# A change to a kernel

A Trainium2 kernel in Tile for eight cores. Each change is traced through the code before it is run; then its result is given, and at the end why.

## The inputs

From the reference program:

~~~python
kernel_name = 'mk_adj_preln_d1_adj_256_ff77d3'
def setup_float32(seed: int = 0):
    np.random.seed(seed)
    _w = jnp.asarray
    def _rec_inputs():
        import jax
        import jax.numpy as jnp
        _gk = jax.random.key(0)
        x = 7.22e-05 + 1 * jax.random.normal(jax.random.fold_in(_gk, 1), (64, 256, 256), jnp.float32)
        _a = jax.random.bernoulli(jax.random.fold_in(_gk, 2), 0.0625, (64, 256, 256))
        _a = jnp.logical_or(_a, jnp.swapaxes(_a, -1, -2))
        _a = jnp.logical_or(_a, jnp.eye(256, dtype=bool))
        _af = _a.astype(jnp.float32)
        adj = _af
        return x, adj
    x, adj = _rec_inputs()
    def _L0_gnn_setup():
        import jax, jax.numpy as jnp
        import numpy as np
        from jax import lax
        DIM = 256
        EPS = 1e-05
        def _bn(h, g, b, m, v):
            scale = g / jnp.sqrt(v + EPS)
            return h * scale[None, :, None] + (b - m * scale)[None, :, None]
        def _conv1d(h, w, pad):
            return lax.conv_general_dilated(h, w, window_strides=(1,), padding=[(pad, pad)], dimension_numbers=('NCH', 'OIH', 'NCH'))
        key = jax.random.key(0)
        ks = jax.random.split(key, 16)
        bs, n, d = (16, 2048, DIM)
        s = 0.05
        return {'x': jax.random.normal(ks[0], (bs, n, d), jnp.float32), 'mask': jnp.ones((bs, n, n), jnp.float32), 'w_se': jax.random.normal(ks[1], (3, d), jnp.float32) * s, 'b_se': jnp.zeros((3,), jnp.float32), 'conv1_w': jax.random.normal(ks[2], (d, d, 1), jnp.float32) * s, 'bn1_g': jnp.ones((d,), jnp.float32), 'bn1_b': jnp.zeros((d,), jnp.float32), 'bn1_m': jnp.zeros((d,), jnp.float32), 'bn1_v': jnp.ones((d,), jnp.float32), 'conv2_w': jax.random.normal(ks[3], (d, d, 17), jnp.float32) * s, 'bn2_g': jnp.ones((d,), jnp.float32), 'bn2_b': jnp.zeros((d,), jnp.float32), 'bn2_m': jnp.zeros((d,), jnp.float32), 'bn2_v': jnp.ones((d,), jnp.float32), 'w_msg': jax.random.normal(ks[4], (d, d), jnp.float32) * s, 'b_msg': jnp.zeros((d,), jnp.float32), 'w_ih': jax.random.normal(ks[5], (3 * d, 2 * d), jnp.float32) * s, 'b_ih': jnp.zeros((3 * d,), jnp.float32), 'w_hh': jax.random.normal(ks[6], (3 * d, d), jnp.float32) * s, 'b_hh': jnp.zeros((3 * d,), jnp.float32)}
    _L0_gnn_all = _L0_gnn_setup()
    _L0_gnn_in = {k: v for k, v in _L0_gnn_all.items() if k in ('w_se', 'b_se', 'conv1_w', 'bn1_g', 'bn1_b', 'bn1_m', 'bn1_v', 'conv2_w', 'bn2_g', 'bn2_b', 'bn2_m', 'bn2_v', 'w_msg', 'b_msg', 'w_ih', 'b_ih', 'w_hh', 'b_hh', )}
    del _L0_gnn_all
    return {
        "x": x,
        "adj": adj,
        "L0_gnn_w_se": _L0_gnn_in["w_se"],
        "L0_gnn_b_se": _L0_gnn_in["b_se"],
        "L0_gnn_conv1_w": _L0_gnn_in["conv1_w"],
        "L0_gnn_bn1_g": _L0_gnn_in["bn1_g"],
        "L0_gnn_bn1_b": _L0_gnn_in["bn1_b"],
        "L0_gnn_bn1_m": _L0_gnn_in["bn1_m"],
        "L0_gnn_bn1_v": _L0_gnn_in["bn1_v"],
        "L0_gnn_conv2_w": _L0_gnn_in["conv2_w"],
        "L0_gnn_bn2_g": _L0_gnn_in["bn2_g"],
        "L0_gnn_bn2_b": _L0_gnn_in["bn2_b"],
        "L0_gnn_bn2_m": _L0_gnn_in["bn2_m"],
        "L0_gnn_bn2_v": _L0_gnn_in["bn2_v"],
        "L0_gnn_w_msg": _L0_gnn_in["w_msg"],
        "L0_gnn_b_msg": _L0_gnn_in["b_msg"],
        "L0_gnn_w_ih": _L0_gnn_in["w_ih"],
        "L0_gnn_b_ih": _L0_gnn_in["b_ih"],
        "L0_gnn_w_hh": _L0_gnn_in["w_hh"],
        "L0_gnn_b_hh": _L0_gnn_in["b_hh"],
    }
def setup_inputs():
    return {k: jnp.asarray(v).astype(jnp.bfloat16) for k, v in setup_float32(0).items()}
~~~

## The kernel

This version passes the check below.

~~~python
import concourse.bass as bass
import concourse.tile as tile
from concourse import mybir
from concourse.masks import make_identity
from concourse.replica_groups import get_cc_xor_peer_info
BF = mybir.dt.bfloat16
F32 = mybir.dt.float32
ALU = mybir.AluOpType
ACTF = mybir.ActivationFunctionType
ALL = ("core_a", "core_b", "hbm")
EPS = 1e-5
def input_shard_spec():
    return {
        "x": (ALL, None, None),
        "adj": (ALL, None, None),
        "L0_gnn_conv2_w": (ALL, None, None),
    }
def kernel(tc, ins, outs):
    nc = tc.nc
    x, adj = ins["x"], ins["adj"]
    g = {k[len("L0_gnn_"):]: v for k, v in ins.items() if k.startswith("L0_gnn_")}
    out = outs[0]
    NP = 4
    from contextlib import ExitStack
    st = ExitStack()
    const = st.enter_context(tc.sbuf_pool(name="const", bufs=1))
    work = st.enter_context(tc.sbuf_pool(name="work", bufs=2))
    cst = ExitStack()
    psp = st.enter_context(tc.psum_pool(name="psp", bufs=8))
    conv = cst.enter_context(tc.sbuf_pool(name="conv", bufs=1))
    def ps(shape, dt=F32, name="ps"):
        return psp.tile(shape, dt, name=name, tag="ps")
    ev1 = const.tile([128, 256, 18], BF, name="ev1")
    ev2 = [conv.tile([128, 256, 24], BF, name="ev2%d" % i) for i in range(3)]
    pid = nc.sync.partition_id()
    ident = const.tile([128, 128], BF, name="ident")
    make_identity(nc, ident[:])
    xs = [const.tile([128, 4, 256], BF, name="xs%d" % j) for j in range(NP)]
    mk = [const.tile([128, 4, 256], BF, name="mk%d" % j) for j in range(NP)]
    def load_pair(eng, dst, src, j):
        eng.dma_start(out=dst[:].rearrange("k (b a) d -> k b (a d)", b=2), in_=src[2 * j:2 * j + 2].rearrange("b (k a) d -> k b (a d)", a=2))
    c2n = const.tile([96, 258, 17], BF, name="c2n", tag="c2n_xc")
    vb = const.tile([128, 2, 14], BF, name="vb")
    wse = const.tile([128, 2, 4], BF, name="wse")
    epsb = const.tile([128, 1], F32, name="epsb")
    junk = const.tile([128, 1], F32, name="junk")
    signs = const.tile([128, 2, 4], F32, name="signs")
    warm = const.tile([128, 512], BF, name="warm")
    wn1 = const.tile([128, 2, 256], BF, name="wn1")
    wnm = const.tile([128, 2, 256], BF, name="wnm")
    gn = const.tile([32, 3, 768], BF, name="gn")
    one0 = const.tile([128, 128], BF, name="one0")
    bmsg = const.tile([128, 256], BF, name="bmsg")
    bse = const.tile([128, 3], BF, name="bse")
    half = const.tile([128, 4], F32, name="half")
    c1 = conv.tile([128, 2, 2, 3, 8, 70], BF, name="c1")
    dT = conv.tile([128, 2, 2, 3, 8, 70], BF, name="dT")
    dS = conv.tile([128, 2, 2, 3, 8, 70], BF, name="dS")
    dD = conv.tile([128, 2, 2, 3, 8, 70], BF, name="dD")
    FG = const.tile([128, 8, 128], BF, name="FG")
    GT = const.tile([128, 8, 128], BF, name="GT")
    FT = const.tile([128, 8, 128], BF, name="FT")
    v = nc.vector
    v.memset(warm[:], 0.0)
    v.memset(one0[:], 0.0)
    v.memset(epsb[:], EPS)
    for i, c in enumerate((1.0, -1.0, 0.5, -0.5)):
        v.memset(signs[:, :, i:i + 1], c)
    v.memset(half[:], -0.5)
    def load_vec(eng, c, n):
        w = g[n][:].shape[0] // 256
        if w == 1:
            eng.dma_start(out=vb[:, :, c], in_=g[n][:].rearrange("(k p) -> p k", p=128))
        else:
            for q in range(w):
                eng.dma_start(out=vb[:, :, c + q], in_=g[n][256 * q:256 * q + 256].rearrange("(k p) -> p k", p=128))
    def load_filters(eng, j):
        to = c2n[32 * j:32 * j + 32].rearrange("p i t -> p (i t)")[:, 17 - 2 * j:17 - 2 * j + 256 * 17]
        eng.dma_start(out=to, in_=g["conv2_w"][:, :, :].rearrange("o i t -> o (i t)"))
    load_pair(nc.sync, xs[0], x, 0)
    load_filters(nc.scalar, 0)
    load_pair(nc.sync, xs[1], x, 1)
    nc.sync.dma_start(out=wn1[:], in_=g["conv1_w"][:, :, 0].rearrange("(t p) i -> p t i", p=128))
    nc.sync.dma_start(out=wnm[:], in_=g["w_msg"][:, :].rearrange("(t p) i -> p t i", p=128))
    nc.sync.dma_start(out=bmsg[:], in_=g["b_msg"][:].partition_broadcast(128))
    load_vec(nc.sync, 7, "bn2_v")
    nc.sync.dma_start(out=bse[:], in_=g["b_se"][:].partition_broadcast(128))
    load_filters(nc.sync, 1)
    load_filters(nc.sync, 2)
    for i, n in enumerate(["bn2_g", "bn2_b", "bn2_m"]):
        load_vec(nc.sync, 4 + i, n)
    load_pair(nc.sync, xs[2], x, 2)
    for lo, hi, n in ((0, 512, "w_ih"), (512, 768, "w_hh")):
        nc.sync.dma_start(out=gn[:, :, lo:hi], in_=g[n][:, :].rearrange("(g o) k -> o g k", g=3)[bass.ds(pid * 32, 32), :, :])
    load_pair(nc.sync, xs[3], x, 3)
    load_vec(nc.sync, 8, "b_ih")
    load_vec(nc.sync, 11, "b_hh")
    load_pair(nc.sync, mk[0], adj, 0)
    load_pair(nc.sync, mk[1], adj, 1)
    load_pair(nc.sync, mk[2], adj, 2)
    load_pair(nc.sync, mk[3], adj, 3)
    cc = cst.enter_context(tc.collective(
        replica_groups=[list(range(8))],
        shared_outs=[ev1[:]] + [e[:] for e in ev2], sems=4))
    ET = mybir.EngineType
    order = ExitStack()
    order.enter_context(tc.manual_schedule(engines={ET.PE, ET.Activation, ET.DVE, ET.Pool}))
    for i, n in enumerate(["bn1_v", "bn1_g", "bn1_m", "bn1_b"]):
        load_vec(nc.gpsimd, (3, 0, 2, 1)[i], n)
    for c in range(3):
        nc.gpsimd.dma_start(out=wse[:, :, c], in_=g["w_se"][c, :].rearrange("(k p) -> p k", p=128))
    def keep_warm(n):
        pwarm = ps([128, 512], F32, "pwarm")
        for _ in range(n):
            nc.tensor.matmul(pwarm[:], lhsT=one0[:], rhs=warm[:], start=True, stop=True)
    for k in range(2):
        cm = c1[:, k].rearrange("p e x b q -> p (e x b) q")
        v.memset(cm[:, :, 0:2], 0.0)
        v.memset(cm[:, :, 66:70], 0.0)
    v.memset(one0[0:1, :], 1.0)
    v.memset(FG[:], 0.0)
    v.memset(FG[:, :, 12:14], 1.0)
    v.memset(FG[:, :, 46:48], 1.0)
    v.memset(GT[:], 0.0)
    pick = const.tile([96, 2, 4, 32], BF, name="pick")
    pk = nc.gpsimd
    pk.memset(pick[:], 0.0)
    for j in range(3):
        one = ident[32 * j:32 * j + 32, 32 * j:32 * j + 32].unsqueeze(1)
        to = pick[32 * j:32 * j + 32]
        lo, hi = ((0, 3), (1, 2), (1, 4))[j]
        pk.tensor_copy(to[:, 0, lo:hi, :], one.to_broadcast([32, hi - lo, 32]))
        if j == 1:
            pk.tensor_scalar(to[:, 0, 2:3, :], one, -1.0, None, ALU.mult)
    pk.tensor_scalar(pick[:, 1], pick[:, 0], -1.0, None, ALU.mult)
    pm1 = const.tile([32, 4, 32], BF, name="pm1")
    idb = ident[:32, :32].unsqueeze(1)
    v.tensor_copy(pm1[:, 0:3, :], idb.to_broadcast([32, 3, 32]))
    v.tensor_scalar(pm1[:, 3:4, :], idb, -1.0, None, ALU.mult)
    def run(fs):
        for f in fs:
            f()
    LN = {}
    def ln_tiles(j):
        LN[j] = [work.tile(sh, F32, name=n) for sh, n in (([128, 4, 6], "stt"), ([128, 4, 2], "mv"), ([128, 4], "rs"), ([128, 4], "nb"))]
        LN[j].append(work.tile([128, 4, 256], BF, name="hp"))
    def ln_sums(j, ts=range(4)):
        for t in ts:
            v.bn_stats(LN[j][0][:, t, :], xs[j][:, t, :])
    def ln_moments(j):
        stt, mv, rs, nb, hp = LN[j]
        for t in range(4):
            v.bn_aggr(mv[:, t, :], stt[:, t, :])
    def ln_scale(j, act):
        stt, mv, rs, nb, hp = LN[j]
        if act:
            nc.scalar.activation(rs[:], mv[:, :, 1], ACTF.Sqrt, bias=epsb[:])
        else:
            v.tensor_scalar(rs[:], mv[:, :, 1], EPS, None, ALU.add)
            nc.gpsimd.tensor_tensor(rs[:], rs[:], half[:, 0:4], ALU.pow)
    def ln_shift(j):
        stt, mv, rs, nb, hp = LN[j]
        v.reciprocal(rs[:], rs[:])
        v.scalar_tensor_tensor(nb[:], mv[:, :, 0], -1.0, rs[:], ALU.mult, ALU.mult)
    def ln_rows(j, on):
        stt, mv, rs, nb, hp = LN[j]
        for t, e in on:
            if e is nc.scalar:
                e.activation(hp[:, t, :], xs[j][:, t, :], ACTF.Identity, scale=rs[:, t:t + 1], bias=nb[:, t:t + 1])
            else:
                e.tensor_scalar(hp[:, t, :], xs[j][:, t, :], mv[:, t, 0:1], rs[:, t:t + 1], ALU.subtract, ALU.mult)
    def ln_stats(j):
        ln_tiles(j)
        ln_sums(j)
        ln_moments(j)
        ln_scale(j, False)
    def ln_apply(j):
        ln_rows(j, [(t, v) for t in range(4)])
    hT = const.tile([128, 2, 2048], BF, name="hT")
    xn = const.tile([128, 2, 2048], BF, name="xn")
    xc = const.tile([128, 2, 8, 2, 128], BF, name="xc", tag="c2n_xc")
    def h_transpose(j, on=(0, 0)):
        evac = []
        for k in range(2):
            ph = ps([128, 4, 128], BF, "ph")
            for t in range(4):
                nc.tensor.transpose(ph[:, t, :], LN[j][4][:, t, k * 128:(k + 1) * 128], ident[:])
            dst, src = hT[:, k, 512 * j:512 * j + 512], ph[:].rearrange("p t q -> p (t q)")
            if on[k] == 0:
                evac.append(lambda dst=dst, src=src: nc.scalar.activation(dst, src, ACTF.Relu))
            else:
                evac.append(lambda dst=dst, src=src: v.tensor_scalar(dst, src, 0.0, None, ALU.max))
        return evac
    m2 = [conv.tile([128, 32, 2, 4, 3], BF, name="m2%d" % i) for i in range(3)]
    inc2 = []
    pcs = {}
    PLACE = ((slice(0, 3), slice(0, 3)), (slice(1, 3), slice(2, 4)), (slice(1, 4), slice(0, 3)))
    def conv_weights(X, ks=(0, 1)):
        for k in ks:
            pc = ps([128, 4, 3, 32], F32, "pc")
            terms = []
            for b in range(3):
                if X:
                    terms.append((b, slice(0, 4), 96, 6 * b, pick[:, 1]))
                t = 6 * b + (0, 1, -1)[X]
                if X and t >= 0:
                    rows = 64 if t + 4 > 16 else 96
                    terms.append((b, slice(0, 4), rows, t, pick[0:rows, 0]))
                else:
                    terms += [(b, to, 32, t + 2 * i, pm1[:, c, :]) for i, (to, c) in enumerate(PLACE) if t + 2 * i >= 0]
            for n, (b, to, rows, t, rhs) in enumerate(terms):
                nc.tensor.matmul(pc[:, to, b, :], lhsT=c2n[0:rows, 128 * k + 1:128 * k + 129, t], rhs=rhs,
                                 start=n == 0, stop=n == len(terms) - 1, skip_group_check=True)
            pcs[X, k] = pc
    def conv_weights_copy(X, ks=(0, 1), copy=nc.scalar.copy):
        for k in ks:
            copy(m2[X][:, :, k].rearrange("p o i b -> p (i b) o"), pcs[X, k][:].rearrange("p i b o -> p (i b) o"))
    def conv_weights_send(X):
        inc2.append(cc.remote_dma_broadcast_einops(ev2[X][:].rearrange("p (r o) f -> p r (o f)", r=8), m2[X][:].rearrange("p o k i b -> p (o k i b)"), remote_sem=cc.sems[1 + X], repeat="R p f -> S p R f"))
    vec = const.tile([128, 2, 14], F32, name="vec")
    s12 = const.tile([128, 2, 2], F32, name="s12")
    b12 = const.tile([128, 2, 2], F32, name="b12")
    b1, s1, b2, s2 = b12[:, :, 0:1], s12[:, :, 0:1], b12[:, :, 1:2], s12[:, :, 1:2]
    sv = const.tile([128, 2, 4], F32, name="sv")
    brz = const.tile([128, 2, 3], F32, name="brz")
    def vectors_scale(n):
        s, b, w = s12[:, :, n], b12[:, :, n], vb[:, :, 4 * n:4 * n + 4]
        return [lambda: v.reciprocal(s, s),
                lambda: v.tensor_tensor(s, s, w[:, :, 0], ALU.mult),
                lambda: v.tensor_tensor(b, s, w[:, :, 2], ALU.mult),
                lambda: v.tensor_tensor(b, w[:, :, 1], b, ALU.subtract)]
    def vectors_root(n):
        nc.scalar.activation(s12[:, :, n], vb[:, :, 4 * n + 3], ACTF.Sqrt, bias=epsb[:])
    def vectors_rest():
        v.tensor_tensor(sv[:], s2.to_broadcast([128, 2, 4]), signs[:], ALU.mult)
    w1t = const.tile([128, 2, 256], BF, name="w1t")
    wmt = const.tile([128, 2, 256], BF, name="wmt")
    def local_weights(wn, wt, copy):
        pw = ps([128, 2, 256], BF, "pw")
        for k in range(2):
            for o in range(2):
                nc.tensor.transpose(pw[:, k, o * 128:(o + 1) * 128], wn[:, o, k * 128:(k + 1) * 128], ident[:])
        return lambda: copy(wt[:], pw[:])
    m1 = const.tile([128, 32, 6, 3], BF, name="m1")
    inc1 = []
    def gate_weights():
        pg = ps([128, 6, 96], BF, "pg")
        for k in range(6):
            for q in range(3):
                nc.tensor.transpose(pg[:, k, 32 * q:32 * q + 32], gn[:, q, k * 128:(k + 1) * 128], ident[:32, :32])
        pcs["g"] = pg
    def gate_weights_send():
        pg = pcs["g"]
        nc.scalar.copy(m1[:].rearrange("p o k g -> p (k g) o"), pg[:].rearrange("p k (g o) -> p (k g) o", g=3))
        inc1.append(cc.remote_dma_broadcast_einops(ev1[:].rearrange("p (r o) f -> p r (o f)", r=8), m1[:].rearrange("p o k g -> p (o k g)"), remote_sem=cc.sems[0], repeat="R p f -> S p R f"))
    def conv1(j):
        jb = slice(2 * j, 2 * j + 2)
        evac = []
        for o in range(2):
            p1 = ps([128, 512], F32, "p1")
            for k in range(2):
                nc.tensor.matmul(p1[:], lhsT=w1t[:, k, o * 128:(o + 1) * 128], rhs=hT[:, k, 512 * j:512 * j + 512], start=k == 0, stop=k == 1)
            for e in range(2):
                evac.append(lambda o=o, e=e, p1=p1: nc.scalar.activation(
                    c1[:, o, e, 0:2, jb, 2:66], p1[:].rearrange("p (b a q e) -> p e a b q", e=2, a=2, b=2)[:, e], ACTF.Relu, bias=b1[:, o, :], scale=s1[:, o, :]))
        return evac
    CS, SS, DS, TS = (t[:].rearrange("p o e x b q -> p o e x (b q)") for t in (c1, dS, dD, dT))
    def sequence_sums(j, xs_=slice(0, 3), first=True):
        f = slice(140 * j, 140 * j + 139)
        f1 = slice(140 * j + 1, 140 * j + 140)
        cf = CS[:, :, :, :, 140 * j:140 * j + 140]
        ops = [lambda: v.tensor_tensor(cf[:, :, :, 2], cf[:, :, :, 0], cf[:, :, :, 1], ALU.add)] if first else []
        for e, fe in ((0, f), (1, f1)):
            ops.append(lambda e=e, fe=fe: v.tensor_tensor(SS[:, :, e, xs_, f], CS[:, :, 0, xs_, fe], CS[:, :, 1, xs_, f], ALU.add))
        return ops
    def sequence_taps(j):
        f = slice(140 * j, 140 * j + 139)
        f1 = slice(140 * j + 1, 140 * j + 140)
        for e in range(2):
            nc.gpsimd.tensor_tensor(TS[:, :, e, :, f], CS[:, :, e, :, f], CS[:, :, e, :, f1], ALU.subtract)
    def sequence_differences(j, e, pairs=1):
        f = slice(140 * j, 140 * (j + pairs) - 1)
        f1 = slice(140 * j + 1, 140 * (j + pairs))
        if e == 0:
            v.tensor_tensor(DS[:, :, 0, :, f], CS[:, :, 1, :, f], CS[:, :, 0, :, f], ALU.subtract)
        else:
            v.tensor_tensor(DS[:, :, 1, :, f], CS[:, :, 0, :, f1], CS[:, :, 1, :, f], ALU.subtract)
    def sequences(j):
        run(sequence_sums(j))
        sequence_taps(j)
        for e in range(2):
            sequence_differences(j, e)
    MS, SE = {}, {}
    sf = const.tile([128, 8, 3], F32, name="sf")
    def messages(j, bs=(0, 1)):
        if j not in MS:
            MS[j] = work.tile([128, 2, 2, 256], BF, name="msg")
            SE[j] = ps([128, 4, 4], F32, "pse")
        msg, pse = MS[j], SE[j]
        evac = []
        for b in bs:
            b0 = 512 * j + 256 * b
            pm = ps([128, 2, 256], F32, "pm")
            bias = bmsg[:].unsqueeze(1).to_broadcast([128, 2, 256])
            if j < 2:
                nc.tensor.matmul(pm[:], lhsT=one0[:], rhs=bias, start=True, stop=False, skip_group_check=True)
            for tt in range(2):
                for k in range(2):
                    lw = hT[:, k, b0 + 128 * tt:b0 + 128 * tt + 128]
                    nc.tensor.matmul(pm[:, tt, :], lhsT=lw, rhs=wmt[:, k, :], start=j >= 2 and k == 0, stop=k == 1, skip_group_check=True)
                    nc.tensor.matmul(pse[:, 2 * b + tt, 0:3], lhsT=lw, rhs=wse[:, k, 0:3], start=k == 0, stop=k == 1)
            if j < 2:
                evac.append(lambda b=b, pm=pm: nc.scalar.activation(msg[:, b], pm[:], ACTF.Relu))
            else:
                evac.append(lambda b=b, pm=pm, bias=bias: (v.tensor_tensor(msg[:, b], pm[:], bias, ALU.add),
                                                           nc.scalar.activation(msg[:, b], msg[:, b], ACTF.Relu)))
        return evac
    def coordinates(j):
        pse = SE[j]
        v.tensor_tensor(sf[:, 4 * (j % 2):4 * (j % 2) + 4, :], pse[:, :, 0:3], bse[:].unsqueeze(1).to_broadcast([128, 4, 3]), ALU.add)
    s2t = const.tile([128, 8, 3], F32, name="s2t")
    sq = const.tile([128, 8, 1], F32, name="sq")
    def features():
        hi, lo = FG[:, :, 32:35], FG[:, :, 35:38]
        v.tensor_tensor(s2t[:], sf[:], sf[:], ALU.mult)
        v.tensor_copy(hi, sf[:])
        v.tensor_reduce(sq[:], s2t[:], mybir.AxisListType.X, ALU.add, negate=True)
        v.tensor_tensor(lo, sf[:], hi, ALU.subtract)
        v.tensor_copy(FG[:, :, 44:45], sq[:])
        v.tensor_scalar(FG[:, :, 0:3], hi, 2.0, None, ALU.mult)
        v.tensor_scalar(FG[:, :, 3:6], hi, 2.0, None, ALU.mult)
        v.tensor_tensor(FG[:, :, 45:46], sq[:], FG[:, :, 44:45], ALU.subtract)
        v.tensor_copy(FG[:, :, 38:44], FG[:, :, 32:38])
        v.tensor_scalar(FG[:, :, 6:9], lo, 2.0, None, ALU.mult)
        v.tensor_scalar(FG[:, :, 9:12], lo, 2.0, None, ALU.mult)
        return v.tensor_copy(FG[:, :, 14:16], FG[:, :, 44:46])
    def features_transpose():
        pf = ps([128, 8, 128], BF, "pf")
        for i in range(8):
            nc.tensor.transpose(pf[:, i, :], FG[:, i, :], ident[:])
        nc.scalar.copy(FT[:], pf[:])
        v.tensor_copy(GT[0:16], FT[32:48])
    AT = {}
    def attend(j, b):
        pmk = ps([128, 2, 256], BF, "pmk")
        for a in range(2):
            mv2 = mk[j][:, 2 * b + a, :].rearrange("n (k q) -> n q k", q=2)
            for tt in range(2):
                nc.tensor.transpose(pmk[:, tt, a * 128:(a + 1) * 128], mv2[:, tt, :], ident[:])
        pd = ps([128, 2, 256], F32, "pd")
        i = 4 * (j % 2) + 2 * b
        for tt in range(2):
            nc.tensor.matmul(pd[:, tt, :], lhsT=FT[:, i + tt, :], rhs=GT[:, i:i + 2, :], start=True, stop=True)
        ex = work.tile([128, 2, 256], BF, name="ex")
        at = work.tile([128, 2, 256], BF, name="at")
        nc.scalar.activation(ex[:], pd[:], ACTF.Exp)
        v.tensor_tensor(at[:], ex[:], pmk[:], ALU.mult)
        AT[j, b] = at
    def aggregate(j, b):
        px = ps([128, 2, 256], F32, "px")
        for o in range(2):
            for tt in range(2):
                nc.tensor.matmul(px[:, o, :], lhsT=MS[j][:, b, tt, o * 128:(o + 1) * 128], rhs=AT[j, b][:, tt, :], start=tt == 0, stop=tt == 1)
        nc.scalar.copy(xn[:, :, 512 * j + 256 * b:512 * j + 256 * b + 256], px[:])
    def gate_functions():
        nc.scalar.activation(junk[:], AT[3, 1][:, 0, 0:1], ACTF.Sigmoid)
    SEQ = {0: 2, 1: 1, 2: 0}
    SHIFT = {0: ((0, -2), (1, -1), (0, 1)), 1: ((1, -2), (0, 0), (1, 1))}
    def prod(X, i, o, gp):
        pp = ps([128, 256], F32, "pp%d" % i)
        d = (dT, dS, dD, dT)[i]
        for k in range(2):
            for b in range(3):
                e, sh = SHIFT[min(i, 1)][b]
                nc.tensor.matmul(pp[:].rearrange("p (b q) -> p b q", b=4), lhsT=ev2[X][:, 128 * o:128 * o + 128, (k * 4 + i) * 3 + b],
                                 rhs=d[:, k, e, SEQ[X], 4 * gp:4 * gp + 4, sh + 2:sh + 66], start=k == 0 and b == 0, stop=k == 1 and b == 2)
        return pp
    hv = hT[:].rearrange("p o (b a q e) -> p o b a q e", a=2, e=2, q=64)
    xv = xc[:].rearrange("p o b a (q e) -> p o b a q e", e=2)
    def conv2(gp):
        gb = slice(4 * gp, 4 * gp + 4)
        def stt_(o, out_, psum, si, in1):
            v.scalar_tensor_tensor(out_[:], psum[:], sv[:, o, si:si + 1], in1[:], ALU.mult, ALU.add)
        acc = [{n: conv.tile([128, 256], F32, name="acc%s%d" % (n, o)) for n in ("s", "M0", "M1")} for o in range(2)]
        for o in range(2):
            pp = prod(0, 1, o, gp)
            nc.scalar.activation(acc[o]["s"][:], pp[:], ACTF.Copy, scale=sv[:, o, 2:3])
            yield
        for o in range(2):
            pp = prod(0, 2, o, gp)
            stt_(o, acc[o]["M0"], pp, 2, acc[o]["s"])
            stt_(o, acc[o]["M1"], pp, 3, acc[o]["s"])
            yield
        for o in range(2):
            pp = prod(0, 0, o, gp)
            stt_(o, acc[o]["M0"], pp, 0, acc[o]["M0"])
            yield
            pp = prod(0, 3, o, gp)
            stt_(o, acc[o]["M1"], pp, 1, acc[o]["M1"])
            yield
        for X in (1, 2):
            a = X - 1
            for o in range(2):
                U = conv.tile([128, 256], F32, name="U", bufs=3)
                V = conv.tile([128, 256], F32, name="V", bufs=3)
                pp = prod(X, 1, o, gp)
                stt_(o, U, pp, 2, acc[o]["M0"])
                stt_(o, V, pp, 2, acc[o]["M1"])
                yield
                pp = prod(X, 2, o, gp)
                stt_(o, U, pp, 2, U)
                stt_(o, V, pp, 3, V)
                for c, W in ((0, U), (1, V)):
                    wv = W[:].rearrange("p (b q) -> p b q", b=4)
                    nc.gpsimd.tensor_tensor(wv, wv, hv[:, o, gb, a, :, c], ALU.add)
                yield
                for i, si, c, W in ((0, 0, 0, U), (3, 1, 1, V)):
                    pp = prod(X, i, o, gp)
                    stt_(o, W, pp, si, W)
                    nc.scalar.activation(xv[:, o, gb, a, :, c], W[:].rearrange("p (b q) -> p b q", b=4), ACTF.Relu, bias=b2[:, o, :])
                    yield
    keep_warm(7)
    ln_tiles(0)
    ln_tiles(1)
    ln_sums(0)
    ln_moments(0)
    ln_scale(0, True)
    conv_weights(0)
    ln_sums(1, (0,))
    ln_shift(0)
    ln_rows(0, [(0, v), (3, nc.scalar), (1, v), (2, v)])
    vectors_root(0)
    w1_copy = local_weights(wn1, w1t, v.tensor_copy)
    keep_warm(2)
    h0 = h_transpose(0, (0, 1))
    wm_copy = local_weights(wnm, wmt, v.tensor_copy)
    w1_copy()
    scale1 = vectors_scale(0)
    scale1.pop(0)()
    ln_sums(1, (1,))
    scale1.pop(0)()
    run(h0)
    wm_copy()
    run(scale1)
    ln_sums(1, (2, 3))
    ln_moments(1)
    conv_weights_copy(0)
    conv_weights_send(0)
    p10 = conv1(0)
    run(p10[:2])
    ln_scale(1, True)
    p10[2]()
    ln_shift(1)
    ln_rows(1, [(0, v), (3, nc.scalar), (1, v), (2, v)])
    p10[3]()
    vectors_root(1)
    m0 = messages(0)
    run(m0)
    conv_weights(1, (0,))
    conv_weights_copy(1, (0,), v.tensor_copy)
    coordinates(0)
    h1 = h_transpose(1, (1, 1))
    run(h1)
    conv_weights(1, (1,))
    conv_weights_copy(1, (1,))
    p11 = conv1(1)
    scale2 = vectors_scale(1)
    for f in sequence_sums(0):
        f()
        scale2.pop(0)()
    sequence_taps(0)
    run(p11)
    sequence_differences(0, 0)
    run(scale2)
    vectors_rest()
    m1_ = messages(1)
    conv_weights(2)
    run(sequence_sums(1, slice(2, 3)))
    sequence_differences(1, 0)
    sequence_differences(0, 1, 2)
    run(sequence_sums(1, slice(0, 2), False))
    run(m1_)
    conv_weights_send(1)
    conv_weights_copy(2)
    sequence_taps(1)
    conv_weights_send(2)
    nc.scalar.activation(junk[:], epsb[:], ACTF.Exp)
    coordinates(1)
    v.tensor_copy(vec[:, :, 4:14], vb[:, :, 4:14])
    v.tensor_tensor(brz[:], vec[:, :, 8:11], vec[:, :, 11:14], ALU.add)
    last = features().ins
    order.close()
    order.enter_context(tc.manual_schedule(engines={ET.PE, ET.Pool}))
    def arrive(X):
        cc.wait_inc(cc.sems[1 + X], inc2[X], acquire=[ev2[X][:]])
    for X in range(3):
        arrive(X)
    def later(f, *a):
        with tc.issue_after(last):
            f(*a)
    pieces = [
        None,
        lambda: later(ln_stats, 2),
        None,
        features_transpose,
        None,
        lambda: later(ln_stats, 3),
        lambda: (gate_weights(), gate_weights_send()),
        lambda: attend(0, 0),
        lambda: (attend(0, 1), later(ln_apply, 2)),
        None,
        lambda: aggregate(0, 0),
        lambda: (aggregate(0, 1), run(h_transpose(2)), later(ln_apply, 3)),
        lambda: attend(1, 0),
        lambda: run(conv1(2)),
        lambda: (aggregate(1, 0), attend(1, 1), sequences(2)),
        lambda: run(h_transpose(3)),
        lambda: (aggregate(1, 1), run(messages(2))),
        lambda: run(conv1(3)),
        lambda: run(messages(3)),
        lambda: sequences(3),
        lambda: (coordinates(2), coordinates(3), features()),
        None,
        None,
        None,
        None,
        None,
        None,
        features_transpose,
        None,
        None,
        None,
        lambda: attend(2, 0),
        lambda: attend(2, 1),
        None,
        lambda: (aggregate(2, 0), attend(3, 0)),
        lambda: (aggregate(2, 1), attend(3, 1), gate_functions()),
        None,
        lambda: aggregate(3, 0),
        lambda: aggregate(3, 1),
    ]
    for gp in range(2):
        for _ in conv2(gp):
            piece = pieces.pop(0) if pieces else None
            if piece:
                piece()
    assert not pieces
    cc.wait_inc(cc.sems[0], inc1[0], acquire=[ev1[:]])
    cst.close()
    units = [(t, 2) for t in range(0, 12, 2)] + [(t, 1) for t in range(12, 16)]
    outp = st.enter_context(tc.sbuf_pool(name="outp", bufs=2, reuse_waits="tile"))
    ob = [outp.tile([128, 7, 256 * T], BF, name="ob%d" % i, bufs=1) for i, (t0, T) in enumerate(units)]
    cc = st.enter_context(tc.collective(replica_groups=[list(range(8))], shared_outs=[o[:] for o in ob], sems=len(units)))
    xf = xc[:].rearrange("p o b a q -> p o (b a q)")
    ov = out[:, :, :].rearrange("(r q) (k a) d -> k r q (a d)", q=8, a=2)
    def rows_of(ranks, batch, t, T):
        return ov[:, ranks, batch, 256 * t:256 * (t + T)]
    def wg(kt, gate, o):
        return ev1[:, 128 * o:128 * o + 128, kt * 3 + gate]
    def to_rank0(logical):
        return get_cc_xor_peer_info(logical, logical % 8)
    def send(i, om):
        t0, T = units[i]
        for arm in tc.SwitchCoreId([ET.Pool, ET.SP], n=128):
            rank = arm.logical % 8
            if rank:
                to = to_rank0(arm.logical)
                cc.remote_dma(ob[i][:, rank - 1, :], om[:].rearrange("p t d -> p (t d)"), remote_sem=cc.sems[i],
                              pid=to.peer_pid, routing_id=to.peer_routing_id, dma_engine_mask=to.peer_dma_mask)
            else:
                total = sum(bin(to_rank0(arm.logical + r).peer_dma_mask).count("1") for r in range(1, 8))
                if i == 0:
                    cc.wait_entry_barrier(synchronizes=[o[:] for o in ob])
                cc.wait_inc(cc.sems[i], total, acquire=[ob[i][:]])
                for t in range(t0, t0 + T, 2):
                    w = min(T, 2)
                    nc.sync.dma_start(out=rows_of(slice(1, 8), t // 2, t % 2, w), in_=ob[i][:, :, 256 * (t - t0):256 * (t - t0 + w)])
    order.close()
    order.enter_context(tc.manual_schedule(engines={ET.PE, ET.Activation, ET.DVE, ET.Pool, ET.SP}))
    late = []
    pos, oms = {}, {}
    GATE_KT = {"r": (0, (4, 5, 2, 3, 0, 1)), "hn": (2, (4, 5)), "in": (2, (2, 3, 0, 1)), "z": (1, (4, 5, 2, 3, 0, 1))}
    def gate_tiles(shape):
        return {n: outp.tile(shape, F32 if n == "t1" else BF, name="g" + n) for n in ("r", "z", "t1", "n", "d", "u")}
    def gate_mm(to, name, o, cs, between=None):
        gate, kts = GATE_KT[name]
        src = (xf[:, 0, cs], xf[:, 1, cs], xn[:, 0, cs], xn[:, 1, cs], hT[:, 0, cs], hT[:, 1, cs])
        for n, kt in enumerate(kts):
            if between and n == 3:
                between()
            nc.tensor.matmul(to, lhsT=wg(kt, gate, o), rhs=src[kt], start=n == 0, stop=n == len(kts) - 1)
    def finish_late():
        while late:
            late.pop(0)()
    def gate_chunk(t0, o):
        cs = slice(128 * t0, 128 * t0 + 256)
        T = gate_tiles([128, 256])
        pr, phn, pin, pz = (ps([128, 256], F32, "p" + n) for n in ("r", "hn", "in", "z"))
        gate_mm(pr[:], "r", o, cs)
        nc.scalar.activation(T["r"][:], pr[:], ACTF.Sigmoid, bias=brz[:, o, 0:1])
        gate_mm(phn[:], "hn", o, cs)
        v.scalar_tensor_tensor(T["t1"][:], phn[:], vec[:, o, 13:14], T["r"][:], ALU.add, ALU.mult)
        gate_mm(pin[:], "in", o, cs)
        v.tensor_tensor(T["t1"][:], pin[:], T["t1"][:], ALU.add)
        nc.scalar.activation(T["n"][:], T["t1"][:], ACTF.Tanh, bias=vec[:, o, 10:11])
        gate_mm(pz[:], "z", o, cs)
        if t0 or not o:
            finish_late()
        v.tensor_tensor(T["d"][:], hT[:, o, cs], T["n"][:], ALU.subtract)
        nc.scalar.activation(T["z"][:], pz[:], ACTF.Sigmoid, bias=brz[:, o, 1:2])
        v.tensor_tensor(T["d"][:], T["d"][:], T["z"][:], ALU.mult)
        nc.gpsimd.tensor_tensor(T["u"][:], T["d"][:], T["n"][:], ALU.add)
        def finish():
            i = t0 // 2
            if i not in pos:
                pos[i] = ps([128, 2, 256], BF, "po")
            for t in range(2):
                nc.tensor.transpose(pos[i][:, t, o * 128:(o + 1) * 128], T["u"][:, 128 * t:128 * t + 128], ident[:])
            if o:
                finish_unit(i)
        late.append(finish)
    def gate_block(t, final):
        cs = slice(128 * t, 128 * t + 128)
        i = units.index((t, 1))
        T = gate_tiles([128, 2, 128])
        pr, phn, pin = (ps([128, 2, 128], F32, "p" + n) for n in ("r", "hn", "in"))
        pz = [ps([128, 128], F32, "pz") for o in range(2)]
        for o in range(2):
            gate_mm(pr[:, o], "r", o, cs)
        for o in range(2):
            nc.scalar.activation(T["r"][:, o], pr[:, o], ACTF.Sigmoid, bias=brz[:, o, 0:1])
            gate_mm(phn[:, o], "hn", o, cs)
        for o in range(2):
            gate_mm(pin[:, o], "in", o, cs)
        gate_mm(pz[0][:], "z", 0, cs)
        for o in range(2):
            v.scalar_tensor_tensor(T["t1"][:, o], phn[:, o], vec[:, o, 13:14], T["r"][:, o], ALU.add, ALU.mult)
            v.tensor_tensor(T["t1"][:, o], pin[:, o], T["t1"][:, o], ALU.add)
            nc.scalar.activation(T["n"][:, o], T["t1"][:, o], ACTF.Tanh, bias=vec[:, o, 10:11])
            if not o:
                nc.scalar.activation(T["z"][:, 0], pz[0][:], ACTF.Sigmoid, bias=brz[:, 0, 1:2])
        finish_late()
        gate_mm(pz[1][:], "z", 1, cs)
        nc.scalar.activation(T["z"][:, 1], pz[1][:], ACTF.Sigmoid, bias=brz[:, 1, 1:2])
        if final:
            pos[i] = [ps([128, 1, 128], F32, "po") for o in range(2)]
            for o in range(2):
                to = pos[i][o][:, 0]
                v.tensor_tensor(T["d"][:, o], hT[:, o, cs], T["n"][:, o], ALU.subtract)
                v.tensor_tensor(T["d"][:, o], T["d"][:, o], T["z"][:, o], ALU.mult)
                nc.tensor.matmul(to, lhsT=ident[:], rhs=xs[t // 4][:, t % 4, 128 * o:128 * o + 128], start=True, stop=False)
                nc.tensor.matmul(to, lhsT=T["n"][:, o], rhs=ident[:], start=False, stop=False)
                nc.tensor.matmul(to, lhsT=T["d"][:, o], rhs=ident[:], start=False, stop=True)
            finish_unit(i)
            return
        v.tensor_tensor(T["d"][:], hT[:, :, cs], T["n"][:], ALU.subtract)
        v.tensor_tensor(T["d"][:], T["d"][:], T["z"][:], ALU.mult)
        nc.gpsimd.tensor_tensor(T["u"][:], T["d"][:], T["n"][:], ALU.add)
        def finish():
            pos[i] = ps([128, 1, 256], BF, "po")
            for o in range(2):
                nc.tensor.transpose(pos[i][:, 0, o * 128:(o + 1) * 128], T["u"][:, o], ident[:])
            finish_unit(i)
        late.append(finish)
    def finish_unit(i):
        u0, W = units[i]
        om = outp.tile([128, W, 256], BF, name="om%d" % i, bufs=1)
        if isinstance(pos[i], list):
            for copy, o in ((nc.scalar.copy, 0), (v.tensor_copy, 1)):
                copy(om[:, :, 128 * o:128 * o + 128], pos[i][o][:])
        else:
            v.tensor_tensor(om[:], pos[i][:], xs[u0 // 4][:, u0 % 4:u0 % 4 + W, :], ALU.add)
        if W > 1:
            dst = out[u0 // 2:u0 // 2 + W // 2].rearrange("b (k a) d -> k b (a d)", a=2)
            nc.sync.dma_start(out=dst, in_=om[:].rearrange("k (b a) d -> k b (a d)", a=2))
        else:
            nc.sync.dma_start(out=rows_of(0, u0 // 2, u0 % 2, 1), in_=om[:, 0, :])
        send(i, om)
    for t0 in range(0, 12, 2):
        for o in range(2):
            gate_chunk(t0, o)
    for t in range(12, 16):
        gate_block(t, t == 15)
    order.close()
    st.close()
~~~

## The check

Each version is built for the chip and then run in the instruction-level simulator with its race detector on. The run must end, and the outputs must be finite and agree with the reference within bounds. A version can fail by a data race, a semaphore race, a deadlock, NaN or inf, wrong values, a read of memory that it has not written, or a refusal by the build. The simulator fills memory that was never written with NaN and refuses most reads of bytes that still belong to an earlier tile. Tile gives a tile its slot at its first write; tiles of one tag take their slots in the order in which the code first writes them, while other ready work may be reordered; a deadlock over slots is found when the kernel is built.

## Change 1, to the kernel above

~~~diff
--- before.py
+++ after.py
@@ -292,6 +292,11 @@
             sequence_differences(j, e)
     MS, SE = {}, {}
     sf = const.tile([128, 8, 3], F32, name="sf")
+    bias = bmsg[:].unsqueeze(1).to_broadcast([128, 2, 256])
+    def messages_bias(j, b):
+        nc.gpsimd.tensor_tensor(MS[j][:, b], MS[j][:, b], bias, ALU.add)
+    def messages_relu(j, b):
+        nc.scalar.activation(MS[j][:, b], MS[j][:, b], ACTF.Relu)
     def messages(j, bs=(0, 1)):
         if j not in MS:
             MS[j] = work.tile([128, 2, 2, 256], BF, name="msg")
@@ -301,19 +306,15 @@
         for b in bs:
             b0 = 512 * j + 256 * b
             pm = ps([128, 2, 256], F32, "pm")
-            bias = bmsg[:].unsqueeze(1).to_broadcast([128, 2, 256])
-            if j < 2:
-                nc.tensor.matmul(pm[:], lhsT=one0[:], rhs=bias, start=True, stop=False, skip_group_check=True)
             for tt in range(2):
                 for k in range(2):
                     lw = hT[:, k, b0 + 128 * tt:b0 + 128 * tt + 128]
-                    nc.tensor.matmul(pm[:, tt, :], lhsT=lw, rhs=wmt[:, k, :], start=j >= 2 and k == 0, stop=k == 1, skip_group_check=True)
+                    nc.tensor.matmul(pm[:, tt, :], lhsT=lw, rhs=wmt[:, k, :], start=k == 0, stop=k == 1, skip_group_check=True)
                     nc.tensor.matmul(pse[:, 2 * b + tt, 0:3], lhsT=lw, rhs=wse[:, k, 0:3], start=k == 0, stop=k == 1)
             if j < 2:
-                evac.append(lambda b=b, pm=pm: nc.scalar.activation(msg[:, b], pm[:], ACTF.Relu))
+                evac.append(lambda b=b, pm=pm: nc.scalar.copy(msg[:, b], pm[:]))
             else:
-                evac.append(lambda b=b, pm=pm, bias=bias: (v.tensor_tensor(msg[:, b], pm[:], bias, ALU.add),
-                                                           nc.scalar.activation(msg[:, b], msg[:, b], ACTF.Relu)))
+                evac.append(lambda b=b, pm=pm: (v.tensor_tensor(msg[:, b], pm[:], bias, ALU.add), messages_relu(j, b)))
         return evac
     def coordinates(j):
         pse = SE[j]
@@ -431,7 +432,6 @@
     ln_rows(0, [(0, v), (3, nc.scalar), (1, v), (2, v)])
     vectors_root(0)
     w1_copy = local_weights(wn1, w1t, v.tensor_copy)
-    keep_warm(2)
     h0 = h_transpose(0, (0, 1))
     wm_copy = local_weights(wnm, wmt, v.tensor_copy)
     w1_copy()
@@ -501,17 +501,19 @@
     pieces = [
         None,
         lambda: later(ln_stats, 2),
-        None,
+        lambda: (messages_bias(0, 0), messages_relu(0, 0)),
         features_transpose,
-        None,
+        lambda: (messages_bias(0, 1), messages_relu(0, 1)),
         lambda: later(ln_stats, 3),
         lambda: (gate_weights(), gate_weights_send()),
+        lambda: (messages_bias(1, 0), messages_relu(1, 0)),
         lambda: attend(0, 0),
         lambda: (attend(0, 1), later(ln_apply, 2)),
-        None,
+        lambda: (messages_bias(1, 1), messages_relu(1, 1)),
         lambda: aggregate(0, 0),
         lambda: (aggregate(0, 1), run(h_transpose(2)), later(ln_apply, 3)),
         lambda: attend(1, 0),
+        None,
         lambda: run(conv1(2)),
         lambda: (aggregate(1, 0), attend(1, 1), sequences(2)),
         lambda: run(h_transpose(3)),
@@ -520,8 +522,6 @@
         lambda: run(messages(3)),
         lambda: sequences(3),
         lambda: (coordinates(2), coordinates(3), features()),
-        None,
-        None,
         None,
         None,
         None,
@@ -636,21 +636,23 @@
         for o in range(2):
             v.scalar_tensor_tensor(T["t1"][:, o], phn[:, o], vec[:, o, 13:14], T["r"][:, o], ALU.add, ALU.mult)
             v.tensor_tensor(T["t1"][:, o], pin[:, o], T["t1"][:, o], ALU.add)
-            nc.scalar.activation(T["n"][:, o], T["t1"][:, o], ACTF.Tanh, bias=vec[:, o, 10:11])
-            if not o:
-                nc.scalar.activation(T["z"][:, 0], pz[0][:], ACTF.Sigmoid, bias=brz[:, 0, 1:2])
+        nc.scalar.activation(T["n"][:, 0], T["t1"][:, 0], ACTF.Tanh, bias=vec[:, 0, 10:11])
+        for o in range(2):
+            nc.scalar.activation(T["z"][:, o], pz[o][:], ACTF.Sigmoid, bias=brz[:, o, 1:2])
+        nc.scalar.activation(T["n"][:, 1], T["t1"][:, 1], ACTF.Tanh, bias=vec[:, 1, 10:11])
+        gate_mm(pz[1][:], "z", 1, cs)
         finish_late()
-        gate_mm(pz[1][:], "z", 1, cs)
-        nc.scalar.activation(T["z"][:, 1], pz[1][:], ACTF.Sigmoid, bias=brz[:, 1, 1:2])
         if final:
             pos[i] = [ps([128, 1, 128], F32, "po") for o in range(2)]
             for o in range(2):
-                to = pos[i][o][:, 0]
-                v.tensor_tensor(T["d"][:, o], hT[:, o, cs], T["n"][:, o], ALU.subtract)
-                v.tensor_tensor(T["d"][:, o], T["d"][:, o], T["z"][:, o], ALU.mult)
-                nc.tensor.matmul(to, lhsT=ident[:], rhs=xs[t // 4][:, t % 4, 128 * o:128 * o + 128], start=True, stop=False)
-                nc.tensor.matmul(to, lhsT=T["n"][:, o], rhs=ident[:], start=False, stop=False)
-                nc.tensor.matmul(to, lhsT=T["d"][:, o], rhs=ident[:], start=False, stop=True)
+                nc.tensor.matmul(pos[i][o][:, 0], lhsT=ident[:], rhs=xs[t // 4][:, t % 4, 128 * o:128 * o + 128], start=True, stop=False)
+            for o in range(2):
+                v.tensor_scalar(T["u"][:, o], T["z"][:, o], -1.0, 1.0, ALU.mult, ALU.add)
+                v.tensor_tensor(T["z"][:, o], T["z"][:, o], hT[:, o, cs], ALU.mult)
+                nc.tensor.matmul(pos[i][o][:, 0], lhsT=T["z"][:, o], rhs=ident[:], start=False, stop=False)
+            for o in range(2):
+                v.tensor_tensor(T["d"][:, o], T["u"][:, o], T["n"][:, o], ALU.mult)
+                nc.tensor.matmul(pos[i][o][:, 0], lhsT=T["d"][:, o], rhs=ident[:], start=False, stop=True)
             finish_unit(i)
             return
         v.tensor_tensor(T["d"][:], hT[:, :, cs], T["n"][:], ALU.subtract)
~~~

### Trace

1. The diff, hunk by hunk.
 - Hunk 1: module-level `bias` (broadcast view of `bmsg`), and `messages_bias` (Pool) and `messages_relu` (ACT), both in place on `MS[j][:, b]` (tag `msg`, 2 slots).
 - Hunk 2: `messages` drops the `one0` bias matmul. `start` becomes `k == 0`. For j<2 the evacuation is a plain ACT copy.
 - Hunk 3: `keep_warm(2)` goes, with one `pwarm` tile of tag `ps`.
 - Hunks 4 and 5: `pieces` gains four bias/relu entries, moves a `None`, and drops two.
 - Hunk 6: `gate_block` reorders `n`, `z` and `gate_mm(pz[1])`; the final block computes (1-z)n + zh, using `T["u"]`.

2. Hunk 1, operands. `nc.gpsimd.tensor_tensor(MS[j][:, b], MS[j][:, b], bias, ALU.add)` has only SBUF operands, so the bar on GpSimd touching PSUM is respected. Shapes: `MS[j][:, b]` is [128, 2, 256] and `bias` is `bmsg` [128, 256] with a size-1 dim broadcast to 2. `bmsg` is filled by the DMA `out=bmsg[:]` near the top. The later helpers use `bias=` only as a keyword, so the name is not shadowed. Closed by that DMA line.

3. Hunk 2, PSUM flags. Does a second `start=True` in the `pm` bank spoil the first half? `pm` is 2*256*4 = 2048 bytes, one bank. Order for tt=0: k=0 start, k=1 accumulate. Then tt=1: k=0 start clears the bits of the whole bank, but tt=0 receives nothing more. Per the Trainium skill's PSUM page, a start clears bits and leaves data, so the tt=0 sums stay. For `pse`, each group of 3 columns also completes k=0, k=1 before the next group starts, and it sits in a different tile. The interleaving of `pm` and `pse` matmuls crosses banks only. Closed.

4. Hunk 2, values. For j=0 and 1 the path is now copy to bf16, add bias on Pool, Relu on ACT. This needs the two added steps for all four (j, b): pieces hold (0,0), (0,1), (1,0), (1,1), each once. For j>=2, the lambda adds the bias on DVE and calls `messages_relu(j, b)` with `b` bound as a default and `j` as the function argument. `MS[j]` exists since `messages` sets it first. The extra bf16 rounding is of rounding size only. Closed.

5. Hunk 4, order of reads. Indices after the change: 2 bias(0,0), 4 bias(0,1), 7 bias(1,0), 8 attend(0,0), 9 attend(0,1), 10 bias(1,1), 11 aggregate(0,0), 12 aggregate(0,1), 13 attend(1,0), 16 aggregate(1,0), 18 aggregate(1,1) then messages(2), 20 messages(3). Each bias/relu is traced before the aggregate that reads it, so each matmul depends on the in-place writes. `messages(2)` reuses the slot of `MS[0]`, last read at index 12; `messages(3)` that of `MS[1]`, last read at 18 earlier on PE. No slot cycle.

6. Could Pool stall for ever? Pool is in program order there: the bias add waits for ACT copies in `run(m0)` and `run(m1_)` and for the DMA that fills `bmsg`, all traced long before. ACT is not under manual order in this section, and `messages_relu` in the four bias/relu pieces waits on Pool only. No return edge. Closed by `order.enter_context(tc.manual_schedule(engines={ET.PE, ET.Pool}))`.

7. Hunk 5, count. Before: `features` piece at 20, six `None`, `features_transpose` at 27. After: two entries were inserted ahead (bias(1,0) at 7 and the `None` at 14; the rest replace `None`), so `features` sits at 22, four `None` at 23 to 26, and `features_transpose` at 27 again. The length is unchanged, under the 48 yields of two `conv2` calls (2+2+4+16 = 24 each). `sequences(3)` is at 21, before conv2(1) begins after piece 23, so `dT`, `dS` and `dD` for batches 4 to 7 are written first. `attend(1, 1)` at 16 reads `FT`/`GT` before their second writing at 27. Closed.

8. Hunk 3. The removed `pwarm` had no reader and no wait; `one0` and `warm` stay initialised by memsets. Closed.

9. Hunk 6, the z gate. Before: `gate_mm(pz[1][:], "z", 1, cs)` then `nc.scalar.activation(T["z"][:, 1], pz[1][:], ...)`. After, in trace order:
 - `gate_mm(pz[0][:], "z", 0, cs)`
 - DVE ops on `t1` for o=0, 1
 - Tanh to `T["n"][:, 0]`
 - `for o in range(2): nc.scalar.activation(T["z"][:, o], pz[o][:], ACTF.Sigmoid, ...)`
 - Tanh to `T["n"][:, 1]`
 - `gate_mm(pz[1][:], "z", 1, cs)`

 Who writes `pz[1]` before the o=1 trip? `pz = [ps([128, 128], F32, "pz") for o in range(2)]` makes a new tile on every call of `gate_block`, and `ps` only calls `psp.tile`. The earlier matmuls write `pr`, `phn`, `pin` and `pz[0]`. No line writes `pz[1]` until `gate_mm`, two statements after the Sigmoid. So the Sigmoid reads a tile with no writer.

10. Can reordering rescue it? Dependencies follow the traced order: a read followed by a write is a WAR edge, so the matmul is put behind the Sigmoid and never ahead. The section is also under `manual_schedule` with both PE and ACT named, which keeps each queue as written. It happens first in `gate_block(12, False)`, again for t=13, 14, 15.

11. What are the bytes? The tile gets its slot at its first write, which has not occurred at the read; of the eight `ps` slots, any one it might use last held another tile (for instance gate-chunk products). Thus the read is of a tile never written, or of bytes belonging to an earlier tile, which is refused. Had it been let through, o=1 of z would be wrong values; as a slot question it could also be a stall at build. The direct fault is the unwritten read.

12. Rest of hunk 6. Final block: `u = 1 - z`, `z = z*h`, `d = u*n`, and PSUM sums xs + zh + (1-z)n; the algebra equals n + (h-n)z. Each `pos[i][o]` has its own tile with one start. `T["u"]` is written before being read. Only `z[:, 1]` is spoiled. `gate_mm(pz[1])` then has no later reader, which confirms that the Sigmoid never gets its product.

13. Weighing. Steps 2 to 8 close. Step 9 is certain on every schedule and first met at t=12. A build-time slot stall or plain wrong values are the lesser alternatives. The forecast is a read of never-written memory.

Verdict before the run: it reads memory that it has not written, or goes out of bounds (chance of passing: 2 in 100).

### Result

The version read memory that it had not written, or went out of bounds.

~~~text
concourse.bass_interp.WorkerFailure: Worker process crashed during simulation: 1 (exit code 1), 2 (exit code 1), 3 (exit code 1), 4 (exit code 1), 5 (exit code 1), 6 (exit code 1), 7 (exit code 1), 8 (exit code 1)
Worker 1 raised RuntimeError: Attempt to read data for psum tensor pz_2549 (id: 171) accessed memory that's potentially conflicting with
- phn_2507 (line 32, id: 163)
(The other workers' errors are in this exception's `raised`, and on stderr.)
~~~

## Trying a fix

Step 9 found this fault: `pz_2549` (id 171) is `pz[1]`, read by the Sigmoid before its `gate_mm`. Its place still belongs to `phn_2507` (id 163, line 32 of the message). The repair must put the product ahead of that loop; the grouped Sigmoids stay.

~~~diff
--- before.py
+++ after.py
@@ -638,8 +638,8 @@
             v.tensor_tensor(T["t1"][:, o], pin[:, o], T["t1"][:, o], ALU.add)
         nc.scalar.activation(T["n"][:, 0], T["t1"][:, 0], ACTF.Tanh, bias=vec[:, 0, 10:11])
+        gate_mm(pz[1][:], "z", 1, cs)
         for o in range(2):
             nc.scalar.activation(T["z"][:, o], pz[o][:], ACTF.Sigmoid, bias=brz[:, o, 1:2])
         nc.scalar.activation(T["n"][:, 1], T["t1"][:, 1], ACTF.Tanh, bias=vec[:, 1, 10:11])
-        gate_mm(pz[1][:], "z", 1, cs)
         finish_late()
         if final:
~~~

Both `pz` tiles now have a product before their Sigmoid, at t=12 to 15. On PE the product still precedes `finish_late()`. Eight `ps` slots hold five gate tiles, one pending `po` and the two final ones; their readers never wait on a later PE write, so no slot cycle is expected. The remaining risk is a fault hidden in the final block's new algebra or in the Pool bias adds, but both trace cleanly. Chance of passing: 91 in 100.

The patched version passed the check.

The run confirms that the matmuls of `pz[1]` had to come before the Sigmoid that reads them. It tests the rest of change 1 only together, and the patched version was not run on a chip. The patch cures the fault and gives up no part of the change; PE keeps its traced order. The cause's "line 32 of the message" is false: line 32 is `return psp.tile(...)` in `ps`.

## Why change 1 failed

A read must follow, in the code's order, the write that fills its tile. The rule comes from the code and the message. In the original kernel, `gate_mm(pz[1][:], "z", 1, cs)` stood directly before its own Sigmoid.

A chip would be harmed: by the code, ACT would take its Sigmoid from whatever the bank held, and the upper half of z would be wrong for blocks 12 to 15 (not run).

The trace in hindsight. Step 9 decided it, and step 10 closed the rescue by reordering. Step 11 named gate-chunk products as the likely old contents, which fits the message. The counts in steps 5 and 7 recount correctly: `features` at 22, `features_transpose` at 27, 24 yields per `conv2`.

Step 1 is wrong to call `bias` module-level: it is local to `kernel`, which changes nothing.

The result settles step 11's open alternatives: the build gave a program and the simulator refused the read, so there was neither a slot stall nor a late comparison of values. The patched version keeps the bias, piece-list and final-block changes that steps 2 to 8 and 12 closed, and it passed with them.

To carry over. When a change regroups per-half PSUM reads into one loop, check for every loop index that the matmuls filling that index's tile still come before that index's read.
